# A change to a kernel

A Trainium2 kernel in raw Bass. Each change is traced through the code before it is run; then its result is given, and at the end why.

## The inputs

The reference program's inputs, by name, type and shape:

~~~text
L0_attn_x: float32 [8, 512, 256]
L0_attn_wq: float32 [64, 256]
L0_attn_wk: float32 [64, 256]
L0_attn_wv: float32 [64, 256]
L0_attn_wo: float32 [256, 64]
L0_ffn_gate_w: float32 [8, 256]
L0_ffn_wg: float32 [8, 256, 352]
L0_ffn_wu: float32 [8, 256, 352]
L0_ffn_wd: float32 [8, 352, 256]
L0_ffn_swg: float32 [256, 704]
L0_ffn_swu: float32 [256, 704]
L0_ffn_swd: float32 [704, 256]
L1_attn_Wq: float32 [256, 256]
L1_attn_bq: float32 [256]
L1_attn_Wk: float32 [256, 256]
L1_attn_bk: float32 [256]
L1_attn_Wv: float32 [256, 256]
L1_attn_bv: float32 [256]
L1_attn_Wp: float32 [256, 256]
L1_attn_bp: float32 [256]
L1_ffn_W1: float32 [8, 256, 1024]
L1_ffn_W2: float32 [8, 1024, 256]
L1_ffn_Wg: float32 [256, 8]
L1_ffn_bg: float32 [8]
~~~

## The kernel

This version passes the check below. Parts that the changes do not touch are left out, as marked.

~~~python
from contextlib import ExitStack
import concourse.bass as bass
from concourse import mybir
F32 = mybir.dt.float32
F32R = mybir.dt.float32r
BF16 = mybir.dt.bfloat16
I32 = mybir.dt.int32
ALU = mybir.AluOpType
ACT = mybir.ActivationFunctionType
AX = mybir.AxisListType
P = 128
B, N, E = 8, 512, 256
TPB = N // P
NT = B * TPB
EC = E // P
D0 = 64
NX = 8
TOP0, TOP1 = 2, 1
INTER = 352
SI = 704
HID = 1024
NBLK0 = NT * TOP0 + NX - 1
NBLK1 = NT * TOP1 + NX - 1
H, DH = 16, 16
G = 4
SLOT = 64
EPS = 1e-5
MASKED = -3.0e38
class Lane:
    def __init__(self, sem):
        self.sem, self.count, self.todo, self.seen = sem, 0, [], {}
    def wait(self, *marks):
        for sem, value in marks:
            if self.seen.get(sem.name, 0) < value:
                self.seen[sem.name] = value
                self.todo.append(lambda e, sem=sem, value=value: e.wait_ge(sem, value))
    def do(self, emit):
        self.todo.append(emit)
    def mark(self, emit):
        self.count += 1
        self.todo.append(lambda e: emit(e).then_inc(self.sem, 1))
        return (self.sem, self.count)
    def dma(self, channel, emit):
        channel[1] += 16
        self.todo.append(lambda e: emit(e).then_inc(channel[0], 16))
        return (channel[0], channel[1])
class Ring:
    def __init__(self, slots, readers=None):
        self.slots, self.readers, self.at = slots, {} if readers is None else readers, 0
        self.taken = set()
    def take(self, lane):
        slot = self.slots[self.at % len(self.slots)]
        self.at += 1
        assert slot not in self.taken, slot
        self.taken.add(slot)
        for part in slot if isinstance(slot, tuple) else (slot,):
            lane.wait(*self.readers.get(part, ()))
        return slot
    def give(self, slot, *marks):
        self.taken.remove(slot)
        for part in slot if isinstance(slot, tuple) else (slot,):
            self.readers[part] = marks
def pipeline(n, steps):
    for t in range(n + len(steps) - 1):
        for k in reversed(range(len(steps))):
            if 0 <= t - k < n:
                steps[k](t - k)
def build(nc, a, out):
    ctx = ExitStack()
    with ctx:
        def sb(name, shape, dt=F32):
            return ctx.enter_context(nc.sbuf_tensor(name, shape, dt))
        def sem(name):
            return ctx.enter_context(nc.semaphore(name))
        def channel(name):
            return [sem(name), 0]
        X = sb("X", [P, NT, E])
        ARENA = 32768
        arena_at = nc.sbuf_base
        arena = sb("arena", [P, ARENA])
        def over(name, word, shape, dt):
            return nc.alloc_sbuf_tensor_at(name, shape, dt, offset=arena_at + 4 * word)
# ... lines 83 to 88 left out
        before = sb("before", [P, P])
# ... lines 90 to 115 left out
        normed = [nc.dram_tensor(f"normed{l}", [NT * P, E], F32, kind="Internal").ap() for l in range(2)]
        resid = nc.dram_tensor("resid", [NT * P, E], F32, kind="Internal").ap()
        results = nc.dram_tensor("results", [NBLK0 * P, E], F32, kind="Internal").ap()
        psum = ctx.enter_context(nc.psum_tensor("psum", [P, 8, 512], F32))
        bank_readers = {}
        def banks(slots):
            return Ring(slots, bank_readers)
# ... lines 123 to 135 left out
        def carve(t, at, *shape):
            n = 1
            for s in shape:
                n *= s
            v = t[:, at:at + n]
            names = "abcd"[:len(shape)]
            if len(shape) > 1:
                v = v.rearrange(f"p ({' '.join(names)}) -> p {' '.join(names)}",
                                **{k: s for k, s in zip(names, shape)})
            return v
        wu0 = carve(arena, 0, NX, EC, 2 * INTER)
        DC = 3
        IC = [P, P, INTER - 2 * P]
        wd0 = carve(arena, 11264, NX, DC, E)
        sgu = carve(arena, 17408, EC, 2, SI)
        SC = [P] * 5 + [SI - 5 * P]
# ... lines 152 to 217 left out
        def norm_stats(b):
            for t in range(b * TPB, (b + 1) * TPB):
                tile_stats(t)
            norm_scale(b)
        def tile_stats(t):
            dve.wait(k_resid[t])
            k_stats[t] = dve.mark(lambda e: e.bn_stats(stats[:, t % (2 * TPB), :], X[:, t, :]))
        def norm_scale(b):
            ts = range(b * TPB, (b + 1) * TPB)
            dve.wait(k_stats[ts[-1]])
            for t in ts:
                m = dve.mark(lambda e, t=t: e.bn_aggr(mv[:, t, :], stats[:, t % (2 * TPB), :]))
            dve.wait(m)
            s = slice(b * TPB, (b + 1) * TPB)
            m = dve.mark(lambda e: e.tensor_scalar(veps[:, s], mv[:, s, 1], EPS, None, ALU.add))
            pool.wait(m)
            k_rstd[b] = pool.mark(lambda e: e.tensor_tensor(rstd[:, s], veps[:, s], minus_half[:, s], ALU.pow))
        def norm_apply(t, dst):
            dve.wait(k_rstd[t // TPB])
            return dve.mark(lambda e: e.tensor_scalar(dst, X[:, t, :], mv[:, t, 0:1], rstd[:, t:t + 1],
                                                      ALU.subtract, ALU.mult))
# ... lines 239 to 241 left out
        def norm_batch(b, ring):
            s = ring.take(dve)
            for t in range(TPB):
                m = norm_apply(b * TPB + t, xn[:, s, t, :])
            return s, m
        def keep_normed(l, b, s, k):
            sp.wait(k)
            return sp.dma(c_norm_out[s], lambda e: e.dma_start(
                normed[l].rearrange("(b t p) c -> p b t c", p=P, t=TPB)[:, b, :, :], xn[:, s, :, :]))
# ... lines 251 to 277 left out
        def a_norm(b):
            st[b]["xn"] = norm_batch(b, xn_ring)
        def a_turn(b):
            s, k = st[b]["xn"]
            xs = xnT_ring.take(act)
            dve.wait(*xnT_ring.readers.get(xs, ()))
            st[b]["xnT"] = xs, transpose_batch(s, k, xnT[:, xs, :, :], tr_banks, xn_ring)
# ... lines 285 to 324 left out
        def a_fold(b):
            s, k = st[b]["en"]
            pe.wait(k)
            bk = a_banks.take(pe)
            m = pe.mark(lambda e: e.matmul(psum[0:D0, bk, 0:E], en_sb[0:D0, s, :], w_o, start=True, stop=True))
            en_readers.give(s, m)
            q = ew_readers.take(act)
            act.wait(m)
            k = act.mark(lambda e: e.activation(ew_sb[0:D0, q, :], psum[0:D0, bk, 0:E], ACT.Copy, scale=scale))
            a_banks.give(bk, k)
            st[b]["ew"] = q, k
# ... lines 336 to 370 left out
        def m_norm(b):
            s, k = norm_batch(b, xn_ring)
            st[b]["xn2"] = s, k, keep_normed(0, b, s, k)
        def m_turn(b):
            s, k, kept = st[b]["xn2"]
            st[b]["kept"] = kept
            st[b]["xnT_all"] = transpose_batch(s, k, xnT_all[:, b, :, :], tr_banks, xn_ring, kept)
        def m_gate(b):
            st[b]["gate"] = gate(0, b, xnT_all[:, b, :, :], st[b]["xnT_all"], a_banks)[1]
# ... lines 380 to 387 left out
            def step(emit):
                m = dve.mark(emit)
                dve.wait(m)
                return m
# ... lines 392 to 500 left out
        def invert(l, ring, at, kept):
            top, nblk = (TOP0, TOP1)[l], (NBLK0, NBLK1)[l]
            CH = 4
# ... lines 504 to 569 left out
        NC = len(SC)
# ... lines 571 to 614 left out
        def run(todo):
            for step in sorted(todo):
                for _, f, args in sorted(todo[step], key=lambda x: x[0]):
                    f(*args)
        def at(todo, step, rank, f, *args):
            todo.setdefault(step, []).append((rank, f, args))
        def load_attention_weights():
            sp.wait(*[m for marks in qT_readers.readers.values() for m in marks])
            sp.dma(c_wc, lambda e: e.dma_start(w_qkv, a["wqkvT"].rearrange("(c p) n -> p c n", p=P)))
            found["wc"] = sp.dma(c_wc, lambda e: e.dma_start(w_p, a["wpT"].rearrange("(c p) n -> p c n", p=P)))
        def find_rows(l, k_gate, ring, at_route, at_invert, kept):
            yield from route(l, k_gate, ring, at_route)
            yield from invert(l, ring, at_invert, kept)
        finder = []
        def find_some(n):
            if not finder:
                finder.append(find_rows(0, st[B - 1]["gate"], a_banks, 2048, 0, [st[b]["kept"] for b in (B - 2, B - 1)]))
            for _ in range(n):
                next(finder[0], None)
        ab = {}
        A_STEPS = [norm_stats, a_norm, a_turn, a_qkv, a_energy, a_fold, a_out, norm_stats, m_norm, m_turn, m_gate]
        PACE, LEAD = 3, 11
# ... lines 637 to 650 left out
        def load_rows(l, b, ring, xs, k_all):
            s = ring.take(pool)
            pool.wait(*k_all)
            return s, pool.dma(c_rows[s], lambda e: e.indirect_dma_start(
                out=xs[:, s, :], out_offset=None, in_=normed[l],
                in_offset=bass.IndirectOffsetOnAxis(ap=token_of[:, l, b:b + 1], axis=0)))
        def turn_rows(s, k, xs, xsT, bring, tring, ring):
            pe.wait(k)
            bk = bring.take(pe)
            for c in range(EC):
                emit = lambda e, c=c: e.transpose(psum[:, bk, c * P:(c + 1) * P], xs[:, s, c * P:(c + 1) * P], ident[:, :])
                m = pe.mark(emit) if c else pe.do(emit)
            ring.give(s, m)
            q = tring.take(act)
            act.wait(m)
            k = act.mark(lambda e: e.activation(xsT[:, q, :], psum[:, bk, 0:E], ACT.Copy))
            bring.give(bk, k)
            return q, k
        def keep_result(b, bk, m, y, y_ring, bring):
            s = y_ring.take(dve)
            dve.wait(m)
            k = dve.mark(lambda e: e.tensor_copy(y[:, s, :], psum[:, bk, 0:E]))
            bring.give(bk, k)
            sp.wait(k)
            k = sp.dma(c_res[s], lambda e: e.dma_start(results[b * P:(b + 1) * P, :], y[:, s, :]))
            y_ring.give(s, k)
            return k
# ... lines 678 to 688 left out
            def load(b):
                if b < 3:
                    pool.wait(k_resid[NT - 1])
                it[b]["xs"] = load_rows(0, b, rx, xs, all_normed)
            def turn(b):
                if b == 0:
                    act.wait(k_resid[NT - 1])
                it[b]["xsT"] = turn_rows(*it[b]["xs"], xs, xsT, t_banks, rt, rx)
# ... lines 697 to 700 left out
                def emit_up(e):
                    x = e.value_load(blk_expert[0:1, 0, b:b + 1], min_val=0, max_val=NX - 1)
                    for u in range(2):
                        for c in range(EC):
                            m = e.matmul(psum[:, pair[u], 0:INTER], xsT[:, q, c * P:(c + 1) * P],
                                         wu0[:, bass.ds(x, 1), c, u * INTER:(u + 1) * INTER],
                                         start=(c == 0), stop=(c == EC - 1))
                    return m
# ... lines 709 to 736 left out
                def emit_down(e):
                    x = e.value_load(blk_expert[0:1, 0, b:b + 1], min_val=0, max_val=NX - 1)
                    for c in range(DC):
                        m = e.matmul(psum[:, bk, 0:E], aT[0:IC[c], q, c * P:(c + 1) * P],
                                     wd0[0:IC[c], bass.ds(x, 1), c, :], start=(c == 0), stop=(c == DC - 1))
                    return m
# ... lines 743 to 749 left out
        def fetch(t, j):
            s = got_ring.take(pool)
            pool.wait(*k_res0)
            k = pool.dma(c_gath[s], lambda e: e.indirect_dma_start(
                out=c_got[:, s, :], out_offset=None, in_=results,
                in_offset=bass.IndirectOffsetOnAxis(ap=slot_of[:, j, t:t + 1], axis=0)))
            got[t, j] = s, k
        def add_fetched(t, j):
            s, k = got[t, j]
            dve.wait(k, k_resid[t])
            k = dve.mark(lambda e: e.scalar_tensor_tensor(
                X[:, t, :], c_got[:, s, :], top_w[:, j, t:t + 1], X[:, t, :], ALU.mult, ALU.add))
            got_ring.give(s, k)
            k_resid[t] = k
        got, got_ring = {}, Ring([0, 1])
        ROWS_S, ROWS_T = 3 * DH, 3 * DH + 2
        NG = H // G
# ... lines 767 to 779 left out
        O_BANK = banks([7])
# ... lines 781 to 785 left out
        def window(i):
            return max(i - 1, 0) * P, min(i + 2, TPB) * P
# ... lines 788 to 798 left out
        def c_norm(b, *tiles):
            if tiles[0] == 0:
                ct[b]["xn_slot"] = xn_ring.take(dve)
            s = ct[b]["xn_slot"]
            for t in tiles:
                k = norm_apply(b * TPB + t, xn[:, s, t, :])
            ct[b]["xn"] = s, k
        def c_turn(b):
            s, k = ct[b]["xn"]
            pool.wait(k, k_bias)
            t0 = b * TPB
            kb = pool.mark(lambda e: e.tensor_tensor(
                X[:, t0:t0 + TPB, :], X[:, t0:t0 + TPB, :],
                b_p[:, :].rearrange("p (o c) -> p o c", o=1).broadcast_to([P, TPB, E]), ALU.add))
            for t in range(TPB):
                k_resid[t0 + t] = kb
            xs = xnT_ring.take(act)
            dve.wait(*xnT_ring.readers.get(xs, ()))
            ct[b]["xnT"] = xs, transpose_batch(s, k, xnT[:, xs, :, :], s_banks, xn_ring)
# ... lines 818 to 853 left out
        def c_low(b, t):
            s, q_in, k_in, qv, kv, ka = ct[b]["hi", t]
            dve.wait(ka)
            dve.do(lambda e: e.tensor_tensor(qv[:, :, 1, :], q_in, qv[:, :, 0, :].bitcast(F32), ALU.subtract))
            kd = dve.mark(lambda e: e.tensor_tensor(kv[:, :, 2, :], k_in, kv[:, :, 0, :].bitcast(F32), ALU.subtract))
            qkv_ring.give(s, ka, kd)
            ct[b]["rows"] = ka, kd
        def rows_to_cols(src, p, dst, lane):
            bk = s_banks.take(pe)
            for t in range(TPB):
                emit = lambda e, t=t: e.transpose(psum[:, bk, t * P:(t + 1) * P], src(t).bitcast(F32), ident[:, :])
                m = pe.mark(emit) if t == TPB - 1 else pe.do(emit)
            lane.wait(m)
            if lane is act:
                k = act.mark(lambda e: e.activation(dst[:, p, :], psum[:, bk, :], ACT.Copy))
            else:
                k = dve.mark(lambda e: e.tensor_copy(dst[:, p, :], psum[:, bk, :]))
            s_banks.give(bk, k)
            return m, k
        def u_cols(u, of, i):
            b, g = divmod(u, NG)
            p = 2 * g + i
            qs = ct[b]["q"]
            pe.wait(*ct[b]["rows"])
            lane = act if of == "k" else dve
            lane.wait(*cols_readers.get(g, ()))
            if of == "k":
                m, k = rows_to_cols(lambda t: k_rows[:, t, p * P:(p + 1) * P], p, kT, lane)
                if p == H // 2 - 1:
                    k_ring.give(ct[b]["k"], m)
            else:
                m, k = rows_to_cols(lambda t: q_rows[:, qs, t, p * P:(p + 1) * P], p, qT, lane)
            un[u].setdefault("cols", []).append(k)
        cols_readers = {}
        def u_scores(u, i, hd):
            b, g = divmod(u, NG)
            lo, hi = window(i)
            w, off = hi - lo, i * P - lo
            pe.wait(*un[u]["cols"])
            p, r = 2 * g + hd // 2, SLOT * (hd % 2)
            bk = s_banks.take(pe)
            m = pe.mark(lambda e: e.matmul(
                psum[:, bk, 0:w], qT[r:r + ROWS_S, p, i * P:(i + 1) * P], kT[r:r + ROWS_S, p, lo:hi],
                start=True, stop=True))
            js = masked_ring.take(dve)
            dve.wait(m)
            k = dve.mark(lambda e: e.tensor_tensor_reduce(
                masked[:, js, 0:w], psum[:, bk, 0:w], mask[:, P - off:P - off + w], 1.0, MASKED,
                ALU.add, ALU.max, mx[:, b % 2, i, G * g + hd:G * g + hd + 1]))
            masked_ring.give(js, k)
            s_banks.give(bk, k)
            un[u]["mx"] = k
        def u_maxima(u):
            b, g = divmod(u, NG)
            qs = ct[b]["q"]
            m_in = mx[:, b % 2, :, G * g:G * g + G]
            rows_of = q_rowsv[:, qs, :, G * g:G * g + G, :]
            dve.wait(un[u]["mx"])
            k = dve.mark(lambda e: e.tensor_scalar(rows_of[:, :, :, ROWS_S], m_in, -1.0, None, ALU.mult))
            dve.wait(k)
            k = dve.mark(lambda e: e.scalar_tensor_tensor(
                rows_of[:, :, :, ROWS_S + 1], m_in, -1.0, rows_of[:, :, :, ROWS_S].bitcast(F32), ALU.mult, ALU.subtract))
            un[u]["maxima"] = k
        def u_cols_again(u, i):
            b, g = divmod(u, NG)
            p = 2 * g + i
            qs = ct[b]["q"]
            pe.wait(un[u]["maxima"])
            m, k = rows_to_cols(lambda t: q_rows[:, qs, t, p * P:(p + 1) * P], p, qT, act)
            if p == H // 2 - 1:
                q_ring.give(qs, m)
            un[u].setdefault("cols2", []).append(k)
        def u_exp(u, j, hd):
            b, g = divmod(u, NG)
            lo, hi = window(j)
            w = hi - lo
            if hd == 0:
                un[u]["pT", j] = pT_ring.take(act)
            s = un[u]["pT", j]
            pe.wait(*un[u]["cols2"])
            p, r = 2 * g + hd // 2, SLOT * (hd % 2)
            bk = s_banks.take(pe)
            m = pe.mark(lambda e: e.matmul(
                psum[:, bk, 0:w], kT[r:r + ROWS_T, p, j * P:(j + 1) * P], qT[r:r + ROWS_T, p, lo:hi],
                start=True, stop=True))
            act.wait(m)
            k = act.mark(lambda e: e.activation(
                pT[:, s, hd, 0:w], psum[:, bk, 0:w], ACT.Exp, scale=1.0 / E ** 0.5))
            s_banks.give(bk, k)
            if hd < G - 1:
                return
            if j == TPB - 1:
                cols_readers[g] = (m,)
            pool.wait(k)
            if j > 0:
                k = pool.mark(lambda e: e.affine_select(
                    out=pT[:, s, :, 0:P], in_=pT[:, s, :, 0:P], compare_op=ALU.is_ge, fill=0.0, base=0,
                    pattern=[[0, G], [1, P]], channel_multiplier=-1))
            if j < TPB - 1:
                k = pool.mark(lambda e: e.affine_select(
                    out=pT[:, s, :, w - P:w], in_=pT[:, s, :, w - P:w], compare_op=ALU.is_ge, fill=0.0, base=0,
                    pattern=[[0, G], [-1, P]], channel_multiplier=1))
            un[u]["pT", j] = s, k
        def u_values(u, j):
            b, g = divmod(u, NG)
            lo, hi = window(j)
            s, k = un[u]["pT", j]
            vs = ct[b]["v"]
            if j == 0:
                un[u]["o"] = O_BANK.take(pe)
            bk = un[u]["o"]
            pe.wait(k, ct[b]["k_v"])
            for hh in range(G):
                emit = lambda e, hh=hh: e.matmul(
                    psum[32 * hh:32 * hh + 32, bk, lo:hi], v32[:, vs, j, G * g + hh, :], pT[:, s, hh, 0:hi - lo],
                    start=(j == 0), stop=(j == TPB - 1), skip_group_check=True)
                m = pe.mark(emit) if hh == G - 1 else pe.do(emit)
            pT_ring.give(s, m)
            if j == TPB - 1:
                if g == NG - 1:
                    v_ring.give(vs, m)
                oT_ring.take(act)
                act.wait(m)
                k = act.mark(lambda e: e.activation(oT, psum[:, bk, :], ACT.Copy))
                O_BANK.give(bk, k)
                un[u]["oT"] = k
        def u_out(u):
            b, g = divmod(u, NG)
            pe.wait(un[u]["oT"])
            bk = s_banks.take(pe)
            for t in range(TPB):
                emit = lambda e, t=t: e.transpose(psum[:, bk, t * P:(t + 1) * P], oT[:, t * P:(t + 1) * P], ident[:, :])
                m = pe.mark(emit) if t == TPB - 1 else pe.do(emit)
            oT_ring.give(0, m)
            if g == 0:
                o_ring.take(dve)
            v = psum[:, bk, :].rearrange("p (t h f) -> p t h f", t=TPB, h=G)
            rec_ring.take(dve)
            dve.wait(m)
            k = dve.mark(lambda e: e.reciprocal(rec, v[:, :, :, DH]))
            dve.wait(k)
            k = dve.mark(lambda e: e.tensor_tensor(
                o[:, :, G * DH * g:G * DH * (g + 1)].rearrange("p t (h d) -> p t h d", h=G), v[:, :, :, 0:DH],
                rec.rearrange("p t (h i) -> p t h i", i=1).broadcast_to([P, TPB, G, DH]), ALU.mult))
            s_banks.give(bk, k)
            rec_ring.give(0, k)
            ct[b]["o"] = k
        def c_project(b, c):
            pe.wait(ct[b]["o"])
            if c == 0:
                oT2_ring.take(act)
            bk = s_banks.take(pe)
            for t in range(TPB):
                emit = lambda e, t=t: e.transpose(
                    psum[:, bk, t * P:(t + 1) * P], o[:, t, c * P:(c + 1) * P], ident[:, :])
                m = pe.mark(emit) if t == TPB - 1 else pe.do(emit)
            act.wait(m)
            k = act.mark(lambda e: e.activation(oT2[:, c, :], psum[:, bk, :], ACT.Copy))
            s_banks.give(bk, k)
            if c == EC - 1:
                o_ring.give(0, m)
            ct[b]["oT2"] = k
        def c_residual(b, half):
            pe.wait(ct[b]["oT2"])
            bk = s_banks.take(pe)
            for t in (2 * half, 2 * half + 1):
                for c in range(EC):
                    emit = lambda e, t=t, c=c: e.matmul(
                        psum[:, bk, (t % 2) * E:(t % 2 + 1) * E], oT2[:, c, t * P:(t + 1) * P], w_p[:, c, :],
                        start=(c == 0), stop=(c == EC - 1))
                    m = pe.mark(emit) if t % 2 and c else pe.do(emit)
            t0 = b * TPB + 2 * half
            dve.wait(m, k_resid[t0])
            k = dve.mark(lambda e: e.tensor_tensor(
                X[:, t0:t0 + 2, :].rearrange("p t c -> p (t c)"), X[:, t0:t0 + 2, :].rearrange("p t c -> p (t c)"),
                psum[:, bk, :], ALU.add))
            s_banks.give(bk, k)
            k_resid[t0] = k_resid[t0 + 1] = k
            if half == 0:
                return
            oT2_ring.give(0, m)
            ct[b]["projected"] = (m,)
            sp.wait(k)
            ct[b]["stored"] = sp.dma(c_resid, lambda e: e.dma_start(
                resid.rearrange("(b t p) c -> p b t c", p=P, t=TPB)[:, b, :, :], X[:, b * TPB:(b + 1) * TPB, :]))
        def d_norm(b, *tiles):
            c_norm(b, *tiles)
            if tiles[-1] == TPB - 1:
                s, k = ct[b]["xn"]
                ct[b]["xn4"] = s, k, keep_normed(1, b, s, k)
        def d_turn(b):
            s, k, ct[b]["kept"] = ct[b]["xn4"]
            xs = xnT_ring.take(act)
            dve.wait(*xnT_ring.readers.get(xs, ()))
            ct[b]["xnT4"] = xs, transpose_batch(s, k, xnT[:, xs, :, :], s_banks, xn_ring, ct[b]["kept"])
        def d_gate(b):
            xs, ks = ct[b]["xnT4"]
            m, ct[b]["gate"] = gate(1, b, xnT[:, xs, :, :], ks, s_banks)
            xnT_ring.give(xs, m)
        k_w = {}
        def load_expert(x):
            sp.wait(*arena_free(x))
            sp.dma(c_w1[x], lambda e: e.dma_start(w1[:, x, :, :], a["w1"][x].rearrange("(c p) n -> p c n", p=P)))
            k_w[x] = sp.dma(c_w1[x], lambda e: e.dma_start(w2[:, x, :, :], a["w2"][x].rearrange("(c p) n -> p c n", p=P)))
        def arena_free(x):
            if x < 2:
                return q_ring.readers[x]
            if x == 2:
                return k_ring.readers[0]
            if x in (3, 4):
                return cols_readers[NG - 1]
            return v_ring.readers[0] + v_ring.readers[1] + (ct[B - 1]["projected"] if x == NX - 1 else ())
        NU = B * NG
        cc = {}
        LOW = -2
        R_COLS, R_EXP, R_VAL, R_AGAIN, D_AGAIN, R_OUT, R_PROJ, D_PROJ, R_QKV = 0.7, 0.5, 2.8, 1.9, 1, 2.7, 1.7, 1, 2.6
        PRE = 4 * NG
        for b in range(B):
            s0 = (b - 1) * PRE - 1
            for i in range(TPB * TOP0):
                t, j = b * TPB + i // TOP0, i % TOP0
                at(cc, s0 - 1 + i, 9, fetch, t, j)
                at(cc, s0 + i, 8, add_fetched, t, j)
                if j == TOP0 - 1:
                    at(cc, s0 + i, 8.5, tile_stats, t)
            at(cc, s0 + 7, 9, norm_scale, b)
            at(cc, s0 + 8, 7, c_norm, b, 0, 1)
            at(cc, s0 + 9, 7, c_norm, b, 2, 3)
            at(cc, s0 + 10, 1.6, c_turn, b)
            for t in range(TPB):
                at(cc, s0 + 11 + t, R_QKV, c_qkv, b, t)
                at(cc, s0 + 12 + t, LOW, c_low, b, t)
        for u in range(NU):
            b, g = divmod(u, NG)
            for n, (of, i) in enumerate((("k", 0), ("k", 1), ("q", 0), ("q", 1))):
                at(cc, 4 * u - 2, n + R_COLS, u_cols, u, of, i)
            for i in range(TPB):
                for hd in range(G):
                    at(cc, 4 * u + i, hd, u_scores, u, i, hd)
                    at(cc, 4 * (u + 1) + i + 1, hd + R_EXP, u_exp, u, i, hd)
                at(cc, 4 * (u + 1) + i + 3, R_VAL, u_values, u, i)
            at(cc, 4 * (u + 1), -1, u_maxima, u)
            for i in range(2):
                at(cc, 4 * (u + 1), R_AGAIN + i * D_AGAIN, u_cols_again, u, i)
            at(cc, 4 * (u + 1) + 7, R_OUT, u_out, u)
            if g == NG - 1:
                s1 = 4 * (u + 1) + 8
                for c in range(EC):
                    at(cc, s1, R_PROJ + D_PROJ * c, c_project, b, c)
                for half in range(TPB // 2):
                    at(cc, s1 + 1, R_PROJ + D_PROJ * half, c_residual, b, half)
                for t in range(TPB):
                    at(cc, s1 + 1 + t // 2, 8, tile_stats, b * TPB + t)
                at(cc, s1 + 2, 9, norm_scale, b)
                at(cc, s1 + 3, 7, d_norm, b, 0, 1)
                at(cc, s1 + 4, 7, d_norm, b, 2, 3)
                at(cc, s1 + 5, 1.6, d_turn, b)
                at(cc, s1 + 5, 9, d_gate, b)
        end = 4 * NU
        at(cc, end - 4, 10, load_expert, 2)
        at(cc, end - 12, 10, load_expert, (B - 2) % 2)
        at(cc, end + 1, 10, load_expert, (B - 1) % 2)
        for x in (3, 4):
            at(cc, end + 5, 10, load_expert, x)
        for x in (5, 6, 7):
            at(cc, end + 10, 10, load_expert, x)
        run(cc)
        for _ in find_rows(1, ct[B - 1]["gate"], s_banks, 4096, 0, [ct[b]["kept"] for b in (B - 2, B - 1)]):
            pass
        k_expert1, k_token1 = found["expert", 1], found["token", 1]
        def experts1():
            h = carve(work, 0, 2, HID)
            hT = carve(work, 2048, 2, HID)
            xs = carve(work, 4096, 3, E)
            xsT = carve(work, 4864, 2, E)
            xr = carve(work, 5376, 4, E)
            y = carve(work, 6400, 3, E)
            rx, rt, rh, ra, rr, ry = (Ring(list(range(n))) for n in (3, 2, 2, 2, 4, 3))
            x_banks, u_banks, t_banks, o_banks = banks([6]), banks([(0, 1), (2, 3)]), banks([(4, 5)]), banks([7])
            it = [dict() for _ in range(NBLK1)]
            k_done = {}
            kept = [k_token1, k_expert1, ct[B - 1]["stored"]] + [ct[b]["kept"] for b in (B - 2, B - 1)]
            HC = HID // P
            def load(b):
                it[b]["xs"] = load_rows(1, b, rx, xs, kept)
            def load_residual(b):
                s = rr.take(pool)
                it[b]["xr"] = s, pool.dma(c_xrow[s], lambda e: e.indirect_dma_start(
                    out=xr[:, s, :], out_offset=None, in_=resid,
                    in_offset=bass.IndirectOffsetOnAxis(ap=token_of[:, 1, b:b + 1], axis=0)))
            def turn(b):
                it[b]["xsT"] = turn_rows(*it[b]["xs"], xs, xsT, x_banks, rt, rx)
            def up(b):
                q, k = it[b]["xsT"]
                pe.wait(k, k_w[min(b, NX - 1)], k_expert1)
                pair = u_banks.take(pe)
                def emit_up(e):
                    x = e.value_load(blk_expert[0:1, 1, b:b + 1], min_val=0, max_val=NX - 1)
                    for u in range(2):
                        for c in range(EC):
                            m = e.matmul(psum[:, pair[u], :], xsT[:, q, c * P:(c + 1) * P],
                                         w1[:, bass.ds(x, 1), c, u * N:(u + 1) * N],
                                         start=(c == 0), stop=(c == EC - 1))
                    return m
                m = pe.mark(emit_up)
                rt.give(q, m)
                s = rh.take(act)
                act.wait(m)
                k = act.mark(lambda e: e.activation(
                    h[:, s, :], psum[:, pair[0]:pair[0] + 2, :].rearrange("p a n -> p (a n)"), ACT.Gelu_apprx_tanh))
                u_banks.give(pair, k)
                it[b]["h"] = s, k
            def turn_h(b):
                s, k = it[b]["h"]
                pe.wait(k)
                pair = t_banks.take(pe)
                for c in range(HC):
                    emit = lambda e, c=c: e.transpose(psum[:, pair[c // 4], (c % 4) * P:(c % 4 + 1) * P],
                                                      h[:, s, c * P:(c + 1) * P], ident[:, :])
                    m = pe.mark(emit) if c % 4 == 3 else pe.do(emit)
                    if c == 3:
                        m0 = m
                rh.give(s, m)
                q = ra.take(dve)
                dve.wait(m0)
                kd = dve.mark(lambda e: e.tensor_copy(hT[:, q, 0:N], psum[:, pair[0], :]))
                dve.wait(m)
                kd = dve.mark(lambda e: e.tensor_copy(hT[:, q, N:2 * N], psum[:, pair[1], :]))
                t_banks.give(pair, kd)
                it[b]["hT"] = q, kd
            def down(b):
                q, k = it[b]["hT"]
                pe.wait(k)
                bk = o_banks.take(pe)
                def emit_down(e):
                    x = e.value_load(blk_expert[0:1, 1, b:b + 1], min_val=0, max_val=NX - 1)
                    for c in range(HC):
                        m = e.matmul(psum[:, bk, 0:E], hT[:, q, c * P:(c + 1) * P], w2[:, bass.ds(x, 1), c, :],
                                     start=(c == 0), stop=(c == HC - 1))
                    return m
                m = pe.mark(emit_down)
                ra.give(q, m)
                r, k = it[b]["xr"]
                s = ry.take(dve)
                dve.wait(m, k)
                k = dve.mark(lambda e: e.tensor_tensor(y[:, s, :], psum[:, bk, 0:E], xr[:, r, :], ALU.add))
                o_banks.give(bk, k)
                rr.give(r, k)
                pool.wait(k)
                k_done[s] = pool.dma(c_out[s], lambda e: e.indirect_dma_start(
                    out=out.rearrange("b n c -> (b n) c"),
                    out_offset=bass.IndirectOffsetOnAxis(ap=token_out[:, b:b + 1], axis=0),
                    in_=y[:, s, :], in_offset=None, bounds_check=NT * P - 1, oob_is_err=False))
                ry.give(s, k_done[s])
            pipeline(NBLK1, [load, lambda b: None, lambda b: (turn(b), load_residual(b)), up, turn_h, down])
            return list(k_done.values())
        sp.wait(*experts1())
        @block.tensor
        def _(e):
            for f in pe.todo:
                f(e)
        @block.scalar
        def _(e):
            for f in act.todo:
                f(e)
        @block.vector
        def _(e):
            for f in dve.todo:
                f(e)
        @block.gpsimd
        def _(e):
            for f in pool.todo:
                f(e)
        @block.sync
        def _(e):
            for f in sp.todo:
                f(e)
def kernel(**inputs):
    import numpy as np
    import concourse.bacc as bacc
    from concourse.bass_utils import run_bass_kernel_spmd
    g = {k: np.asarray(v) for k, v in inputs.items()}
    arrays = {
        "x": g["L0_attn_x"],
        "wkvT": np.concatenate([g["L0_attn_wk"], g["L0_attn_wv"]]).T,
        "wqT": g["L0_attn_wq"].T,
        "woT": g["L0_attn_wo"].T,
        "gate0T": g["L0_ffn_gate_w"].T,
        "wg": g["L0_ffn_wg"], "wu": g["L0_ffn_wu"], "wd": g["L0_ffn_wd"],
        "swg": g["L0_ffn_swg"], "swu": g["L0_ffn_swu"], "swd": g["L0_ffn_swd"],
        "wqkvT": np.concatenate([g["L1_attn_Wq"], g["L1_attn_Wk"], g["L1_attn_Wv"]]).T,
        "bqkv": np.concatenate([g["L1_attn_bq"], g["L1_attn_bk"], g["L1_attn_bv"]]),
        "wpT": g["L1_attn_Wp"].T, "bp": g["L1_attn_bp"],
        "w1": g["L1_ffn_W1"], "w2": g["L1_ffn_W2"], "gate1": g["L1_ffn_Wg"], "bg": g["L1_ffn_bg"],
    }
    arrays = {f"in_{k}": np.ascontiguousarray(v) for k, v in arrays.items()}
    nc = bacc.Bacc("TRN2", target_bir_lowering=False, num_devices=1)
    aps = {k[3:]: nc.dram_tensor(k, v.shape, mybir.dt.from_np(v.dtype), kind="ExternalInput").ap()
           for k, v in arrays.items()}
    out = nc.dram_tensor("out", arrays["in_x"].shape, F32, kind="ExternalOutput").ap()
    build(nc, aps, out)
    return run_bass_kernel_spmd(nc, [arrays], core_ids=[0]).results[0]["out"]
~~~

## The check

Each version is built for the chip and then run in the instruction-level simulator with its race detector on. The run must end, and the outputs must be finite and agree with the reference within bounds. A version can fail by a data race, a semaphore race, a deadlock, NaN or inf, wrong values, a read of memory that it has not written, or a refusal by the build. The simulator fills memory that was never written with NaN and refuses most reads of bytes that still belong to an earlier tile.

## Change 1, to the kernel above

~~~diff
--- before.py
+++ after.py
@@ -1065,8 +1065,8 @@
             return v_ring.readers[0] + v_ring.readers[1] + (ct[B - 1]["projected"] if x == NX - 1 else ())
         NU = B * NG
         cc = {}
-        LOW = -2
-        R_COLS, R_EXP, R_VAL, R_AGAIN, D_AGAIN, R_OUT, R_PROJ, D_PROJ, R_QKV = 0.7, 0.5, 2.8, 1.9, 1, 2.7, 1.7, 1, 2.6
+        LOW = 0.6
+        R_COLS, R_EXP, R_VAL, R_AGAIN, D_AGAIN, R_OUT, R_PROJ, D_PROJ, R_QKV = 0.7, 0.5, 1.8, 2.9, 1, 2.7, 1.7, 1, 2.6
         PRE = 4 * NG
         for b in range(B):
             s0 = (b - 1) * PRE - 1
~~~

### Trace

1. The diff, in order.
   - `LOW` goes from -2 to 0.6. It ranks `c_low(b, t)`, which touches q_rows, k_rows and `qkv_ring`.
   - `R_VAL` goes from 2.8 to 1.8. It ranks `u_values`, which touches pT, v32, PSUM bank 7, oT, `v_ring`, `O_BANK` and `oT_ring`.
   - `R_AGAIN` goes from 1.9 to 2.9. It ranks `u_cols_again` at 2.9 and 3.9, which touches an `s_banks` bank, qT and `q_ring`.
   - No step number, shape or semaphore changes.

2. Does `c_low` still precede its readers?
   - With s0 = 16(b-1)-1, `c_qkv(b,t)` is at 16(b-1)+10+t, rank 2.6, and `c_low(b,t)` is one step later.
   - For b=0, the `c_low` steps are -5, -4, -3 and -2. `u_cols(0,...)` is at 4·0-2 = -2, ranks 0.7 to 3.7.
   - For b=3, `c_low(3,3)` is at 46 and `u_cols(12,...)` is at 46. For b=7 both are at 110.
   - Rank 0.6 sorts before 0.7, so `ct[b]["rows"] = ka, kd` holds tile 3 when `pe.wait(*ct[b]["rows"])` is emitted. The margin is 0.1, and it is enough.

3. Could `qkv_ring` be taken while still held? `c_low(b,t)` gives at rank 0.6, and `c_qkv(b,t+1)` runs in the same step at 2.6. The give remains ahead. The body of `c_qkv` is left out, so its take is not visible, but its rank is unchanged and later than the give.

4. Could the later `c_low` overwrite k_rows that PE still reads?
   - The last k transpose of batch b-1 is u=4(b-1)+3, i=1, at step 16(b-1)+10, rank 1.7, where `k_ring.give` is called. `c_low(b,0)` comes at +11.
   - The k_ring take is in the omitted `c_qkv`. The visible `dve.wait(ka)` puts the DVE write after the ACT work of that tile. The move makes the write later, so it opens no new overlap with older readers.

5. `u_cols_again(u,i)` is at 4u+4.
   - Score matmuls run at 4u..4u+3, and the first `u_exp(u,0,·)` is at 4u+5. For u=0 that is 0..3, then 4, then 5. For u=31 it is 124..127, then 128, then 129.
   - Could ACT overwrite qT under a score matmul? The transpose is issued on PE after `pe.wait(un[u]["maxima"])`, and ACT waits for its mark. The Trainium skill's TensorE page states that matmuls start and complete in program order, so the score reads are over.
   - `u_exp(u-1,3,·)`, in the same step, reads other p indices of qT and kT, or group 3's when g=0. `u_exp(u,...)` waits on `cols2`, filled at 2.9 and 3.9 of the step before.

6. `q_ring` at the tail: for u=31 the give is at step 128, rank 3.9. `load_expert(1)` is at end+1 = 129 and reads `q_ring.readers[1]` after it. `load_expert(0)` is at 116, after batch 6's give at 112. The next batch's `c_qkv` for the same slot comes ten steps after a give. All of these hold.

7. `u_values(u,j)` is at 4u+7+j, rank 1.8, and `u_exp(u,j,·)` is at 4u+5+j.
   - The pT mark from Pool is set two steps earlier, so `un[u]["pT", j]` exists.
   - At step 4u+7, exp j=2 takes its pT slot at 0.5, before values j=0 gives at 1.8. Previously the give was at 2.8, also after the take. The slot demand is the same.

8. Is there a new crossing? `u_values(u+1,0)` and `u_out(u)` share step 4u+11; the former moves from 2.8, after `u_out` at 2.7, to 1.8, before it.
   - Bank 7 was last read by the ACT copy into oT at 4u+10, and `O_BANK.give(bk, k)` recorded that mark. `O_BANK.take(pe)` waits for it, so the `start=True` matmul cannot reach bank 7 early.
   - oT is not rewritten until `u_values(u+1,3)` at 4u+14. `u_out` gives `oT_ring` at 4u+11, so the taken assertion and the wait both hold.
   - The four starts land on quadrants 0, 32, 64 and 96, whose zero regions are separate. The j order within the unit is unchanged.

9. `v_ring.give` for g=3 is at 16b+22. The slot's next use, batch b+2, begins at 16b+26. `load_expert` 5..7 at 138 follows the last give at 134 and `projected` at 137.

10. Can a cycle of waits arise? Every printed wait names a mark already emitted in one global order, and each lane keeps that order. A reordering that finds all its dictionary entries therefore makes no cycle here. `rows_to_cols`, `u_scores` and `u_exp` each take and give their `s_banks` bank inside one call, so the shifted rotation meets `readers` waits.

11. Weighing: `transpose_batch`, `gate` and `c_qkv` are left out, and they only see a different bank rotation. The riskiest new access is the start of `u_values(u+1,0)` on bank 7 ahead of `u_out(u)`, closed by `bk = un[u]["o"]` coming from `O_BANK.take(pe)` after `O_BANK.give(bk, k)`. The narrowest ordering is 0.6 against 0.7, and it holds. The forecast is that the version passes.

Verdict before the run: it passes the check (chance of passing: 94 in 100).

### Result

The version passed the check.

## Why change 1 passed

A near version failed with a data race:

~~~text
RaceCondition: Single-core race (core 0)
WRITE(k_rows_50) without proper synchronization with prior op READ(k_rows_50) which is PE instruction #1674, but this WRITE is only synchronized with PE instructions through #1668.
Prior Instruction I-6577 :  PE Matmult out=[dt.float32@psum_set+1920:[[4096, 128], [1, 128]]] in=[dt.float32@ident_set:[[128, 128], [1, 128]], dt.float32@k_rows_50_set+3072:[[4096, 128], [1, 128]]] start_tensor_calc=True stop_tensor_calc=True is_transpose=True tile_size=(128, 128) tile_position=(0, 0)  update:S[s_pe]++1
[cut]
~~~

From that version to this one:

~~~diff
--- before.py
+++ after.py
@@ -1066,5 +1066,5 @@
         NU = B * NG
         cc = {}
-        LOW = 1.2
+        LOW = 0.6
         R_COLS, R_EXP, R_VAL, R_AGAIN, D_AGAIN, R_OUT, R_PROJ, D_PROJ, R_QKV = 0.7, 0.5, 1.8, 2.9, 1, 2.7, 1.7, 1, 2.6
         PRE = 4 * NG
~~~

The tightest place is the order of `c_low` against `u_cols`. `c_low(b, 3)` and the first `u_cols` of batch b share a step: -2 for b=0, 46 for b=3, 110 for b=7. `LOW = 0.6` sorts below `R_COLS` 0.7, so `ct[b]["rows"] = ka, kd` already holds tile 3's marks when `pe.wait(*ct[b]["rows"])` is emitted, and the PE read follows the DVE write.

The near version had `LOW = 1.2`. There `u_cols(u, "k", 0)` at 0.7 came first and waited only on tile 2's marks. `c_low(b, 3)` then wrote `kv[:, :, 2, :]` after `dve.wait(ka)`, which names no transpose of that tile. The message fits. The prior op is a PE transpose reading `k_rows_50_set+3072` with row step 4096, that is tile 3 of four 1024-word tiles at p=0, and it carries the mark. The WRITE was synchronized with PE only through #1668, not #1674. The message does not print the writing instruction; likely it is tile 3's ACT write, which `ka` marks and which the PE read did not wait for either. The rule, from the code, is that lists are emitted in rank order and a wait can name only marks already made.

The move of `u_values` holds through its ring: `O_BANK.take(pe)` waits for the copy that read bank 7. The move of `u_cols_again` stays inside step 4u+4, after the unit's score matmuls and before its first `u_exp`, which waits on `cols2`.

The trace in hindsight. Step 2 decided it: the same-step meeting at -2, 46 and 110 and the 0.6 against 0.7 order, which the near version breaks. The recount agrees for the exp, value and output steps, the tail (112, 116, 128, 129) and the late loads (134, 137, 138). Steps 3, 4, 6 and 9 lean on takes in the left-out `c_qkv`; step 3 and step 4 say so, while step 6 and step 9 do not. Step 11's "they only see a different bank rotation" is a guess about unseen bodies. The pass settles those doubts for the simulator; nothing was run on a chip.

To carry over. When a rank moves in a hand-made schedule, compare it with every rank in the same step whose function reads the dictionary entry it writes: where the entry already holds older marks, as `ct[b]["rows"]` does, a consumer emitted first waits on those, and the late write can then race its read.
